# A change to a kernel

A Trainium2 kernel in raw Bass. Each change is traced through the code before it is run; then its result is given, and at the end why.

## The inputs

From the reference program:

~~~python
kernel_name = 'mk_macaron_d1_jaxref_r8_4e8ae1'
~~~

The reference program's inputs, by name, type and shape:

~~~text
L0_attn_x: float32 [4, 512, 128]
L0_attn_in_proj_w: float32 [512, 128]
L0_attn_conv_w: float32 [256, 1, 4]
L0_attn_conv_b: float32 [256]
L0_attn_x_proj_w: float32 [40, 256]
L0_attn_dt_proj_w: float32 [256, 8]
L0_attn_dt_proj_b: float32 [256]
L0_attn_A_log: float32 [256, 16]
L0_attn_D: float32 [256]
L0_attn_out_proj_w: float32 [128, 256]
L0_ffn_gate_w: float32 [8, 128]
L0_ffn_w1: float32 [8, 512, 128]
L0_ffn_w2: float32 [8, 128, 512]
L0_ffn_w3: float32 [8, 512, 128]
~~~

## The kernel

This version passes the check below. Parts that the changes do not touch are left out, as marked.

~~~python
from contextlib import ExitStack
import concourse.bass as bass
from concourse import mybir
B, L, H = 4, 512, 128
TILES = L // 128
F, E = 512, 8
FC = F // 128
DI, DS, DC, DR = 256, 16, 4, 8
DH = DI // 128
LN_EPS = 1e-5
JITTER = 2 * 0.01
BC_ROWS = 96
RING_A = 4
STATE_POSITIONS = 2.0
POOL_CHUNKS = (0, 1, 2, 3)
RING_Q = 4
RING_H = 5
def schedule():
    between = {}
    def put(at, *steps):
        between.setdefault(int(at), []).extend(steps)
    def gates(kind, b, at):
        put(at, ("stats", kind, b))
        put(at + 1, ("norm", kind, b))
        put(at + 3, ("turn", kind, b))
        put(at + 4, ("gate", kind, b))
        put(at + 6, ("weigh", kind, b))
        put(at + 8, ("gate_turn", kind, b))
    put(0, ("gate", "in", 0))
    put(2, ("weigh", "in", 0))
    put(4, ("gate_turn", "in", 0))
    for b in range(1, B):
        gates("in", b, 12 * b)
    def mixer(b, at, free):
        put(at, ("post", 1, b), ("stats", "mid", b))
        put(at + 1, ("norm", "mid", b))
        put(at + 3, ("turn", "mid", b))
        at = max(at + 4, free - 1)
        put(at, ("in_proj", b, 0))
        put(at + 1, ("in_proj", b, 1), ("conv", b))
        put(at + 2, ("in_proj", b, 2))
        put(at + 3, ("conv_silu", b), ("in_proj", b, 3))
        put(at + 4, ("x_dbl", b))
        put(at + 5, ("dt_proj", b, 0))
        put(at + 6, ("dt_proj", b, 1))
        put(at + 7, ("sp_one", b))
        put(at + 8, ("softplus", b))
        at += 9
        put(at, ("decays", b, 0))
        put(at, ("drive", b, 0))
        at += 1
        for s in range(DS):
            x = at + s * STATE_POSITIONS
            if s % 2 == 0 and s + 2 < DS:
                put(x + 1, ("decays", b, s // 2 + 1))
            put(x, ("scan", b, s, 0))
            put(x + STATE_POSITIONS / 3, ("scan", b, s, 1))
            if s + 1 < DS:
                put(x + 2 * STATE_POSITIONS / 3, ("drive", b, s + 1))
            put(x + 2 * STATE_POSITIONS / 3, ("read", b, s))
        at = int(at + DS * STATE_POSITIONS) + 1
        put(at, ("out_proj", b))
        gates("out", b, at)
        return at, at + 9
    steps, jobs = [("stats", "in", 0), ("norm", "in", 0), ("split", 0), ("turn", "in", 0)], []
    left = {1: [(1, b, e) for b in range(B) for e in range(E)],
            2: [(2, b, e) for b in range(B) for e in range(E)]}
    at, free, ready = 0, 0, {}
    owed = []
    def pay(n):
        for _ in range(min(n, len(owed))):
            steps.append(owed.pop(0))
    while left[1] or left[2]:
        k = len(jobs)
        can = left[2] and ready.get(left[2][0][1], 10 ** 9) <= at
# ... lines 76 to 79 left out
        else:
            pay(FC + 1)
            for p in sorted(p for p in between if p <= at):
                steps += between.pop(p)
            at += 1
            continue
        jobs.append(job)
        for f in range(FC):
            if job[:2] == (1, 0) and f == 0 and job[2] + 1 < E:
                steps.append(("split", job[2] + 1))
            steps.append(("up", k, f))
            pay(2 if f == 2 else 1)
            for p in sorted(p for p in between if p <= at):
                steps += between.pop(p)
            at += 1
        owed += [("down", k, 0), ("down", k, 1), ("spread", k), ("down", k, 2), ("down", k, 3)]
        if job[2] == E - 1:
            if job[0] == 1:
                free, ready[job[1]] = mixer(job[1], at + FC, free)
            else:
                put(at + FC, ("post", 2, job[1]))
    pay(FC + 1)
    for p in sorted(between):
        steps += between[p]
    return steps, jobs
def macaron_kernel(nc: bass.Bass, x, w13, w2, gate, in_proj, vecs, a_log, x_proj, dt_proj, out_proj,
                   ident, pick, rank, out):
    fp32, fp32r, bf16 = mybir.dt.float32, mybir.dt.float32r, mybir.dt.bfloat16
    ALU, ACT, AX = mybir.AluOpType, mybir.ActivationFunctionType, mybir.AxisListType
    STEPS, JOBS = schedule()
    SCRATCH_STAGES = ("turn", "gate", "gate_turn", "spread", "post", "in_proj", "x_dbl", "dt_proj",
                      "out_proj")
    USE, NORM, GATE, HALVED = {}, {}, {}, {}
    for step in STEPS:
        if step[0] in SCRATCH_STAGES:
# ... lines 115 to 121 left out
    LAST_JOB = {(ffn, b): k for k, (ffn, b, e) in enumerate(JOBS)}
    ADDS = [sum(1 for j in JOBS[:k + 1] if j[2]) for k in range(len(JOBS))]
    POSTS = [s for s in STEPS if s[0] == "post"]
    ctx = ExitStack()
    with ctx:
        def sb(name, shape, dt=fp32):
            return ctx.enter_context(nc.sbuf_tensor(name, shape, dt))
        def bank(name, shape=(128, 512), dt=fp32):
            return ctx.enter_context(nc.psum_tensor(name, list(shape), dt))
        def sem(name):
            return ctx.enter_context(nc.semaphore(name))
# ... lines 133 to 139 left out
        vec = sb("vec", [128, DH, DC + 3])
# ... lines 141 to 147 left out
        pick_bf = sb("pick_bf", [128, 40], bf16)
# ... lines 149 to 151 left out
        stats = sb("stats", [128, TILES, 6])
# ... lines 153 to 160 left out
        spread = sb("spread", [128, 2, L])
        scaled = sb("scaled", [128, 2, L])
        ysum = sb("ysum", [128, 2, L])
        GT = TILES
# ... lines 165 to 175 left out
        xs = sb("xs", [128, DH, DC - 1 + L])
# ... lines 177 to 181 left out
        drive = sb("drive", [128, DH, L])
        state = sb("state", [128, DH, L])
        prod = sb("prod", [128, 2, DH, L])
        decay = sb("decay", [128, RING_A, DH * L])
        bc = sb("bc", [BC_ROWS, L], bf16)
        staged = decay
        dt_relu, sp_exp, sp_one, sp_ln = drive, state, prod[:, 0], prod[:, 1]
        tanh_u = state
        bc_rest = prod[0:BC_ROWS, 0, 0, :]
        dt_low = prod[0:DR, 0, 1, :]
        bc_mid = prod[:, 1, 0, :].bitcast(bf16)[0:BC_ROWS, 0:L]
        ps_a = [bank(f"ps_a{i}") for i in range(2)]
        ps_b = [bank(f"ps_b{i}") for i in range(2)]
        ps_down = bank("ps_down")
        ps_B = bank("ps_B")
        ps_C = bank("ps_C")
        scratch = bank("scratch")
# ... lines 199 to 214 left out
        scratch_read = sem("scratch_read")
# ... lines 216 to 228 left out
        conv_done = sem("conv_done")
        tanh_u_done = sem("tanh_u_done")
        u_done = sem("u_done")
        tanh_z = sem("tanh_z")
        dt_low_done = sem("dt_low_done")
        bc_hi_done = sem("bc_hi_done")
        bc_done = sem("bc_done")
        sp_exp_done = sem("sp_exp_done")
# ... lines 237 to 239 left out
        mamba_set = sem("mamba_set")
        decay_done = sem("decay_done")
        B_done = sem("B_done")
        drive_done = sem("drive_done")
        scan_done = sem("scan_done")
        C_done = sem("C_done")
        prod_done = sem("prod_done")
        y_added = sem("y_added")
        gated = sem("gated")
        dve_chain = sem("dve_chain")
        pool_chain = sem("pool_chain")
        EARLY, LATE = 4, 6
        block = ctx.enter_context(nc.Block())
        def rows(name, b):
            return res[:, b * TILES:(b + 1) * TILES, :]
        def tile(ap, j):
            return ap[:, j * 128:(j + 1) * 128]
        def pool_chunks(n):
            return sum(1 for g in range(n % FC) if g in POOL_CHUNKS) + n // FC * len(POOL_CHUNKS)
        def h_is_done(engine, g):
            if g % FC in POOL_CHUNKS:
                engine.wait_ge(h_pool_done, pool_chunks(g + 1))
            else:
                engine.wait_ge(h_dve_done, g + 1 - pool_chunks(g + 1))
# ... lines 264 to 267 left out
            def load_w13(e):
                if e >= RING_A:
                    sp.wait_ge(w_lo_done, e - RING_A + 1)
                sp.dma_start(staged[:, e % RING_A, :], w13[:, e, :]).then_inc(w13_in[e % RING_A], 16)
# ... lines 272 to 294 left out
            def stats_(kind, b):
                n = NORM["norm", kind, b]
                pool.wait_ge(norm_stats, n + 1)
                nc.gpsimd.tensor_scalar(rstd[:, n % 2, :], mv[:, n % 2, :, 1], LN_EPS, None, ALU.add).then_inc(pool_chain, 1)
                chain[0] += 1
                pool.wait_ge(pool_chain, chain[0])
                nc.gpsimd.tensor_tensor(rstd[:, n % 2, :], rstd[:, n % 2, :], mhalf[:, :], ALU.pow).then_inc(norm_rstd, 1)
            def up(k, f):
                if f not in POOL_CHUNKS:
                    return
                g = k * FC + f
                pool.wait_ge(b_copied, pool_chunks(g + 1))
                pool.wait_ge(q_done, g + 1)
                nc.gpsimd.tensor_tensor(h[:, g % RING_H, :], h[:, g % RING_H, :], act[:, g % RING_Q, :],
                                        ALU.mult).then_inc(h_pool_done, 1)
            def down(k, f):
                ffn, b, e = JOBS[k]
                if f < FC - 1 or e == 0:
                    return
                n = ADDS[k]
                pool.wait_ge(scaled_done, k + 1)
                if n > 1:
                    pool.wait_ge(added, n - 1)
                nc.gpsimd.tensor_tensor(ysum[:, ffn - 1, :], ysum[:, ffn - 1, :], scaled[:, n % 2, :],
                                        ALU.add).then_inc(added, 1)
            def read(b, s):
                n = b * DS + s
                pool.wait_ge(prod_done, n + 1)
                if n:
                    pool.wait_ge(y_added, n)
                nc.gpsimd.tensor_tensor(y[:, :, :], y[:, :, :], prod[:, n % 2], ALU.add).then_inc(y_added, 1)
# ... lines 326 to 330 left out
        def _(sc):
# ... lines 332 to 338 left out
            def split(e):
                sc.wait_ge(w13_in[e % RING_A], 16 * (e // RING_A + 1))
                nc.scalar.activation(w13_hi[:, e, :], staged[:, e % RING_A, :], ACT.Copy).then_inc(w_hi_done, 1)
                if e == 1:
                    sc.wait_ge(late_in, 16 * LATE)
                    nc.scalar.activation(a_neg[:, :, :], a_neg[:, :, :], ACT.Exp).then_inc(a_exp, 1)
            def turn(kind, b):
                n = USE["turn", kind, b]
                sc.wait_ge(scratch_ready, n + 1)
                if kind == "mid":
                    nc.scalar.activation(xm[:, :], scratch[:, :], ACT.Copy).then_inc(scratch_read, 1)
                else:
                    nc.scalar.activation(x_hi[:, b, :], scratch[:, :], ACT.Copy).then_inc(x_hi_done, 1)
            def gate(kind, b):
                n = GATE["gate", kind, b]
                t = TILES
                sc.wait_ge(gate_gap, n + 1)
                nc.scalar.activation(expo[:, :, 0:t, :], gap[:, :, 0:t, :], ACT.Exp, scale=-1.0).then_inc(gate_exp, 1)
            def gate_turn(kind, b):
                sc.wait_ge(scratch_ready, USE["gate_turn", kind, b] + 1)
                nc.scalar.activation(wt[:, b, :], scratch_bf[0:3 * E, 0:L], ACT.Copy).then_inc(scratch_read, 1)
            def up(k, f):
                g = k * FC + f
                sc.wait_ge(up_done, g + 1)
                if g >= RING_Q:
                    h_is_done(sc, g - RING_Q)
                nc.scalar.activation(act[:, g % RING_Q, :], ps_a[g % 2][:, :], ACT.Tanh, scale=0.5).then_inc(act_done, 1)
                if f in POOL_CHUNKS:
                    if g >= RING_H:
                        sc.wait_ge(down_done, g - RING_H + 1)
                    nc.scalar.activation(h[:, g % RING_H, :], ps_b[g % 2][:, :], ACT.Copy).then_inc(b_copied, 1)
            def spread_(k):
                sc.wait_ge(scratch_ready, USE["spread", k] + 1)
                if k >= 2:
                    sc.wait_ge(scaled_done, k - 1)
                nc.scalar.activation(spread[:, k % 2, :], scratch[:, :], ACT.Copy).then_inc(scratch_read, 1)
            def in_proj_(b, i):
                sc.wait_ge(scratch_ready, USE["in_proj", b, i] + 1)
                if i < DH:
                    if b:
                        sc.wait_ge(conv_done, DH * b)
                    nc.scalar.activation(xs[:, i, DC - 1:], scratch[:, :], ACT.Copy).then_inc(scratch_read, 1)
                else:
                    if b:
                        sc.wait_ge(gated, b)
                    nc.scalar.activation(silu_z[:, i - DH, :], scratch[:, :], ACT.Tanh, scale=0.5).then_inc(tanh_z, 1)
            def conv_(b):
                if b:
                    sc.wait_ge(prod_done, DS * b)
                for i in range(DH):
                    sc.wait_ge(conv_done, DH * b + i + 1)
                    nc.scalar.activation(tanh_u[:, i, :], u[:, i, :], ACT.Tanh, scale=0.5).then_inc(tanh_u_done, 1)
            def x_dbl(b):
                sc.wait_ge(scratch_ready, USE["x_dbl", b] + 1)
                if b:
                    sc.wait_ge(y_added, DS * b)
                nc.scalar.activation(dt_low[:, :], scratch[BC_ROWS:BC_ROWS + DR, :], ACT.Copy, scale=0.5).then_inc(dt_low_done, 1)
                if b:
                    sc.wait_ge(B_done, DS * b)
                    sc.wait_ge(C_done, DS * b)
                nc.scalar.activation(bc[:, :], scratch[0:BC_ROWS, :], ACT.Copy, scale=0.5).then_inc(bc_hi_done, 1)
            def dt_proj_(b, i):
                sc.wait_ge(scratch_ready, USE["dt_proj", b, i] + 1)
                bias = vec[:, i, DC + 1:DC + 2]
                nc.scalar.activation(dt_relu[:, i, :], scratch[:, :], ACT.Relu, bias=bias)
                if i:
                    sc.wait_ge(u_done, DH * (b + 1))
                nc.scalar.activation(sp_exp[:, i, :], scratch[:, :], ACT.Abs, bias=bias).then_inc(scratch_read, 1)
                if i == DH - 1:
                    sc.wait_ge(scratch_read, USE["dt_proj", b, i] + 1)
                    nc.scalar.activation(sp_exp[:, :, :], sp_exp[:, :, :], ACT.Exp, scale=-1.0).then_inc(sp_exp_done, 1)
            def sp_one_(b):
                sc.wait_ge(sp_one_done, b + 1)
                nc.scalar.activation(sp_ln, sp_one, ACT.Ln).then_inc(sp_ln_done, 1)
            def decays(b, w):
                sc.wait_ge(dt_done, b + 1)
                if b == 0 and w == 0:
                    sc.wait_ge(w_lo_done, E)
                    sc.wait_ge(a_neg_done, 1)
                for s in (2 * w, 2 * w + 1):
                    n = b * DS + s
                    if n >= RING_A:
                        sc.wait_ge(scan_done, DH * (n - RING_A + 1))
                    for i in range(DH):
                        nc.scalar.activation(decay[:, n % RING_A, i * L:(i + 1) * L], dt[:, i, :], ACT.Exp,
                                             scale=a_neg[:, i, s:s + 1]).then_inc(decay_done, 1)
            stages = {"split": split, "turn": turn, "gate": gate, "gate_turn": gate_turn, "up": up,
                      "spread": spread_, "in_proj": in_proj_, "conv": conv_, "x_dbl": x_dbl,
                      "dt_proj": dt_proj_, "sp_one": sp_one_, "decays": decays}
            for stage, *which in STEPS:
# ... lines 429 to 431 left out
        def _(pe):
            pe.wait_ge(consts_cast, 1)
            def begin(*step):
                n = USE[step]
                if n:
                    pe.wait_ge(scratch_read, n)
                return n
            def turn(kind, b):
                begin("turn", kind, b)
                pe.wait_ge(norm_done, NORM["norm", kind, b] + 1)
                rows_ = xm[:, :].rearrange("p (t h) -> p t h", h=H) if kind == "mid" else normed
                for j in range(TILES):
                    last = nc.tensor.transpose(tile(scratch, j), rows_[:, j, :], eye[:, :])
                last.then_inc(scratch_ready, 1)
            def gate_(kind, b):
                begin("gate", kind, b)
                for j in range(TILES):
                    for n, (xx, gg) in enumerate(((x_hi, gate_hi), (x_hi, gate_lo), (x_lo, gate_hi))):
                        last = nc.tensor.matmul(scratch[:, j * E:(j + 1) * E], tile(xx[:, b, :], j), gg[:, :],
                                                start=(n == 0), stop=(n == 2))
                last.then_inc(scratch_ready, 1)
            def gate_turn(kind, b):
                begin("gate_turn", kind, b)
                pe.wait_ge(gate_done, GATE["gate", kind, b] + 1)
                for j in range(TILES):
                    last = nc.tensor.transpose(tile(scratch_bf[0:3 * E, :], j),
                                               wparts[:, j, :, :].rearrange("p c e -> p (c e)"), eye_bf[:, :])
                last.then_inc(scratch_ready, 1)
# ... lines 460 to 478 left out
            def spread_(k):
                ffn, b, e = JOBS[k]
                begin("spread", k)
                nc.tensor.matmul(scratch[:, :], pick_bf[0:3 * E, 32 + e:33 + e].broadcast_to([3 * E, 128]),
                                 wt[:, b, :], start=True, stop=True).then_inc(scratch_ready, 1)
            def down(k, f):
                ffn, b, e = JOBS[k]
                g = k * FC + f
                if f == 0:
                    if (ffn, b) == (1, 0):
                        pe.wait_ge(w2_in[e], 16)
                    if k:
                        pe.wait_ge(scaled_done, k)
                h_is_done(pe, g)
                nc.tensor.matmul(ps_down[:, :], w2_sb[:, e, f, :], h[:, g % RING_H, :],
                                 start=(f == 0), stop=(f == FC - 1)).then_inc(down_done, 1)
            def post(ffn, b):
                begin("post", ffn, b)
                pe.wait_ge(added, ADDS[LAST_JOB[ffn, b]])
                for j in range(TILES):
                    last = nc.tensor.transpose(tile(scratch, j), tile(ysum[:, ffn - 1, :], j), eye[:, :])
                last.then_inc(scratch_ready, 1)
            def in_proj_(b, i):
                begin("in_proj", b, i)
                if b == 0 and i == 0:
                    pe.wait_ge(late_in, 16 * LATE)
                nc.tensor.matmul(scratch[:, :], tile(in_w, i), xm[:, :], start=True, stop=True).then_inc(scratch_ready, 1)
            def x_dbl(b):
                begin("x_dbl", b)
                pe.wait_ge(u_done, DH * (b + 1))
                for i in range(DH):
                    last = nc.tensor.matmul(scratch[0:BC_ROWS + DR, :], x_w[:, i, :], u[:, i, :],
                                            start=(i == 0), stop=(i == DH - 1))
                last.then_inc(scratch_ready, 1)
            def dt_proj_(b, i):
                begin("dt_proj", b, i)
                pe.wait_ge(dt_low_done, b + 1)
                nc.tensor.matmul(scratch[:, :], tile(dt_w, i), dt_low[:, :], start=True, stop=True)\
                    .then_inc(scratch_ready, 1)
            def drive_(b, s):
                n = b * DS + s
                pe.wait_ge(bc_done, b + 1)
                if n:
                    pe.wait_ge(drive_done, n)
                nc.tensor.matmul(ps_B[:, :], pick_bf[0:BC_ROWS, s:s + 1].broadcast_to([BC_ROWS, 128]), bc[:, :],
                                 start=True, stop=True).then_inc(B_done, 1)
            def read(b, s):
                n = b * DS + s
                if n:
                    pe.wait_ge(prod_done, n)
                nc.tensor.matmul(ps_C[:, :], pick_bf[0:BC_ROWS, DS + s:DS + s + 1].broadcast_to([BC_ROWS, 128]),
                                 bc[:, :], start=True, stop=True).then_inc(C_done, 1)
            def out_proj_(b):
                begin("out_proj", b)
                pe.wait_ge(gated, b + 1)
                for j in range(TILES):
                    for i in range(DH):
                        last = nc.tensor.matmul(tile(scratch, j), tile(y[:, i, :], j), out_w[:, i, :],
                                                start=(i == 0), stop=(i == DH - 1))
                last.then_inc(scratch_ready, 1)
            stages = {"turn": turn, "gate": gate_, "gate_turn": gate_turn, "up": up, "spread": spread_,
                      "down": down, "post": post, "in_proj": in_proj_, "x_dbl": x_dbl, "dt_proj": dt_proj_,
                      "drive": drive_, "read": read, "out_proj": out_proj_}
            for stage, *which in STEPS:
                if stage in stages:
                    stages[stage](*which)
        @block.vector
        def _(dve):
            chain = [0]
            def then(instruction):
                chain[0] += 1
                instruction.then_inc(dve_chain, 1)
                dve.wait_ge(dve_chain, chain[0])
            TT, TS, STT = nc.vector.tensor_tensor, nc.vector.tensor_scalar, nc.vector.scalar_tensor_tensor
# ... lines 553 to 558 left out
            def split(e):
                dve.wait_ge(w_hi_done, e + 1)
                TT(w13_lo[:, e, :], staged[:, e % RING_A, :], w13_hi[:, e, :].bitcast(fp32),
                   ALU.subtract).then_inc(w_lo_done, 1)
                if e == 1:
                    dve.wait_ge(a_exp, 1)
                    TS(a_neg[:, :, :], a_neg[:, :, :], -1.0, None, ALU.mult).then_inc(a_neg_done, 1)
# ... lines 566 to 578 left out
            def norm(kind, b):
# ... lines 580 to 586 left out
                else:
# ... lines 588 to 590 left out
                    if at:
                        dve.wait_ge(scratch_ready, USE[("turn",) + tuple(others[at - 1])] + 1)
                for j in range(TILES):
                    last = TS(dst[:, j, :], xx[:, j, :], mv[:, n % 2, j, 0:1], rstd[:, n % 2, j:j + 1], ALU.subtract, ALU.mult)
                last.then_inc(norm_done, 1)
            def turn(kind, b):
                if kind == "mid":
                    return
                dve.wait_ge(x_hi_done, HALVED["turn", kind, b] + 1)
                TT(x_lo[:, b, :], scratch[:, :], x_hi[:, b, :].bitcast(fp32), ALU.subtract).then_inc(scratch_read, 1)
            def gate_(kind, b):
                n = GATE["gate", kind, b]
                use = USE["gate", kind, b]
                t = TILES
                def each(ap):
                    return ap.unsqueeze(2).broadcast_to([128, t, E])
                sco, siz, tmp, fst = score[:, 0:t, :], keep[:, 1, 0:t, :], gtmp[:, 0:t, :], first[:, 0:t]
                rnk = rank_sb[:, :].unsqueeze(1).broadcast_to([128, t, E])
                dve.wait_ge(scratch_ready, use + 1)
                nc.vector.tensor_copy(sco.rearrange("p t e -> p (t e)"), scratch[:, 0:t * E]).then_inc(scratch_read, 1)
                dve.wait_ge(scratch_read, use + 1)
                STT(siz, sco, -1.0, sco, ALU.mult, ALU.max)
                for i in range(2):
                    m, ht = top[:, i, 0:t], hot[:, i, 0:t, :]
                    src = sco if i == 0 else tmp
                    then(nc.vector.tensor_reduce(m, src, AX.X, ALU.max))
                    TT(gap[:, i, 0:t, :], each(m), sco, ALU.subtract)
                    then(TT(ht, src, each(m), ALU.is_equal))
                    then(TT(ht, ht, rnk, ALU.mult))
                    then(nc.vector.tensor_reduce(fst, ht, AX.X, ALU.max))
                    then(TT(ht, ht, each(fst), ALU.is_equal))
                    if i == 0:
                        then(STT(tmp, ht, -3.0e38, sco, ALU.mult, ALU.add))
                TT(keep[:, 0, 0:t, :], siz, each(top[:, 0, 0:t]), ALU.max)
                last = TT(keep[:, 1, 0:t, :], siz, each(top[:, 1, 0:t]), ALU.max)
                then(last)
                for i in range(2):
                    last = STT(keep[:, i, 0:t, :], keep[:, i, 0:t, :], JITTER, gap[:, i, 0:t, :], ALU.mult, ALU.is_ge)
                then(last)
                for i in range(2):
                    last = TS(gap[:, i, 0:t, :], gap[:, i, 0:t, :], 0.0, None, ALU.max)
                last.then_inc(gate_gap, 1)
                then(TT(keep[:, 1, 0:t, :], keep[:, 1, 0:t, :], hot[:, 0, 0:t, :], ALU.subtract))
# ... lines 634 to 636 left out
                def each(ap):
                    return ap.unsqueeze(2).broadcast_to([128, t, E])
# ... lines 639 to 660 left out
            def up(k, f):
                g = k * FC + f
                dve.wait_ge(act_done, g + 1)
                STT(act[:, g % RING_Q, :], act[:, g % RING_Q, :], 1.0, ps_a[g % 2][:, :], ALU.add, ALU.mult).then_inc(q_done, 1)
                if f in POOL_CHUNKS:
                    return
                if g >= RING_H:
                    dve.wait_ge(down_done, g - RING_H + 1)
                dve.wait_ge(q_done, g + 1)
                TT(h[:, g % RING_H, :], act[:, g % RING_Q, :], ps_b[g % 2][:, :], ALU.mult).then_inc(h_dve_done, 1)
            def down(k, f):
# ... lines 672 to 676 left out
                if e == 0:
                    dst = ysum[:, ffn - 1, :]
                    if b:
                        dve.wait_ge(scratch_ready, USE["post", ffn, b - 1] + 1)
                else:
                    n = ADDS[k]
                    dst = scaled[:, n % 2, :]
                    if n > 2:
                        dve.wait_ge(added, n - 2)
                TT(dst, ps_down[:, :], spread[:, k % 2, :], ALU.mult).then_inc(scaled_done, 1)
            def post(ffn, b):
                dve.wait_ge(scratch_ready, USE["post", ffn, b] + 1)
                xx = rows(res, b).rearrange("p t h -> p (t h)")
                STT(xx, scratch[:, :], 0.25, xx, ALU.mult, ALU.add).then_inc(scratch_read, 1)
            def conv_(b):
                if b:
                    dve.wait_ge(mamba_set, b)
                dve.wait_ge(scratch_read, USE["in_proj", b, DH - 1] + 1)
                for c in range(DC):
                    for i in range(DH):
                        src, tap = xs[:, i, c:c + L], vec[:, i, c:c + 1]
                        if c == 0:
                            last = TS(u[:, i, :], src, tap, vec[:, i, DC:DC + 1], ALU.mult, ALU.add)
                        else:
                            last = STT(u[:, i, :], src, tap, u[:, i, :], ALU.mult, ALU.add)
                        if c == DC - 1:
                            last.then_inc(conv_done, 1)
                    if c < DC - 1:
                        then(last)
            def conv_silu(b):
                for i in range(DH):
                    dve.wait_ge(tanh_u_done, DH * b + i + 1)
                    STT(u[:, i, :], tanh_u[:, i, :], 1.0, u[:, i, :], ALU.add, ALU.mult).then_inc(u_done, 1)
            def in_proj_(b, i):
                if i >= DH:
                    dve.wait_ge(tanh_z, DH * b + i - DH + 1)
                    STT(silu_z[:, i - DH, :], silu_z[:, i - DH, :], 1.0, scratch[:, :], ALU.add,
                        ALU.mult).then_inc(scratch_read, 1)
            def x_dbl(b):
                dve.wait_ge(bc_hi_done, b + 1)
                use = USE["x_dbl", b]
                if b:
                    dve.wait_ge(y_added, DS * b)
                STT(bc_rest[:, :], scratch[0:BC_ROWS, :], 0.5, bc[:, :], ALU.mult, ALU.subtract).then_inc(scratch_read, 1)
                dve.wait_ge(scratch_read, use + 1)
                then(nc.vector.tensor_copy(bc_mid[:, :], bc_rest[:, :]))
                nc.vector.tensor_copy(bc[32:64, :], bc_mid[32:64, :])
                TT(bc[64:96, :], bc_rest[64:96, :], bc_mid[64:96, :], ALU.subtract).then_inc(bc_done, 1)
            def sp_one_(b):
                dve.wait_ge(sp_exp_done, b + 1)
                TS(sp_one, sp_exp[:, :, :], 1.0, None, ALU.add).then_inc(sp_one_done, 1)
            def softplus(b):
                dve.wait_ge(sp_one_done, b + 1)
                STT(sp_exp[:, :, :], sp_one, -1.0, sp_exp[:, :, :], ALU.add, ALU.subtract)
                dve.wait_ge(sp_ln_done, b + 1)
                then(STT(sp_ln, sp_one, 1.0, sp_ln, ALU.is_gt, ALU.mult))
                then(TT(sp_exp[:, :, :], sp_ln, sp_exp[:, :, :], ALU.subtract))
                if b:
                    dve.wait_ge(decay_done, DH * DS * b)
                TT(dt[:, :, :], dt_relu[:, :, :], sp_exp[:, :, :], ALU.add).then_inc(dt_done, 1)
                for i in range(DH):
                    TS(y[:, i, :], u[:, i, :], vec[:, i, DC + 2:DC + 3], 0.5, ALU.mult, ALU.mult)
                dve.wait_ge(dt_done, b + 1)
                STT(dtu[:, :, :], dt[:, :, :], 0.5, u[:, :, :], ALU.mult, ALU.mult).then_inc(mamba_set, 1)
            def drive_(b, s):
                n = b * DS + s
                dve.wait_ge(B_done, n + 1)
                if s == 0:
                    dve.wait_ge(mamba_set, b + 1)
                else:
                    dve.wait_ge(scan_done, DH * n)
                TT(drive[:, :, :], dtu[:, :, :], ps_B[:, :].unsqueeze(1).broadcast_to([128, DH, L]),
                   ALU.mult).then_inc(drive_done, 1)
            def scan(b, s, i):
                n = b * DS + s
                dve.wait_ge(decay_done, DH * n + i + 1)
                dve.wait_ge(drive_done, n + 1)
                if n:
                    dve.wait_ge(prod_done, n)
                nc.vector.tensor_tensor_scan(state[:, i, :], decay[:, n % RING_A, i * L:(i + 1) * L], drive[:, i, :],
                                             0.0, ALU.mult, ALU.add).then_inc(scan_done, 1)
            def read(b, s):
                n = b * DS + s
                dve.wait_ge(C_done, n + 1)
                dve.wait_ge(scan_done, DH * (n + 1))
                if n >= 2:
                    dve.wait_ge(y_added, n - 1)
                TT(prod[:, n % 2], state[:, :, :], ps_C[:, :].unsqueeze(1).broadcast_to([128, DH, L]),
                   ALU.mult).then_inc(prod_done, 1)
            def out_proj_(b):
                dve.wait_ge(y_added, DS * (b + 1))
                STT(y[:, :, :], y[:, :, :], 0.5, silu_z[:, :, :], ALU.mult, ALU.mult).then_inc(gated, 1)
                dve.wait_ge(scratch_ready, USE["out_proj", b] + 1)
                xx = rows(res, b).rearrange("p t h -> p (t h)")
                TT(xx, scratch[:, :], xx, ALU.add).then_inc(scratch_read, 1)
            stages = {"split": split, "stats": stats_, "norm": norm, "turn": turn, "gate": gate_,
                      "weigh": weigh, "up": up, "down": down,
                      "post": post, "in_proj": in_proj_, "conv": conv_, "conv_silu": conv_silu, "x_dbl": x_dbl,
                      "sp_one": sp_one_, "softplus": softplus, "drive": drive_, "scan": scan, "read": read, "out_proj": out_proj_}
            for stage, *which in STEPS:
                if stage in stages:
                    stages[stage](*which)
def kernel(L0_attn_x, L0_attn_in_proj_w, L0_attn_conv_w, L0_attn_conv_b, L0_attn_x_proj_w, L0_attn_dt_proj_w,
# ... lines 780 to 784 left out
    def halves(a):
        a = np.asarray(a)
        return a.reshape(DH, 128, -1).transpose(1, 0, 2)
# ... lines 788 to 794 left out
    arrays = {
# ... lines 796 to 808 left out
        "rank": np.tile(np.arange(E, 0, -1, dtype=np.float32), (128, 1)),
# ... lines 810 to 812 left out
    args = [nc.dram_tensor(name, a.shape, mybir.dt.from_np(a.dtype), kind="ExternalInput").ap()
            for name, a in arrays.items()]
    out = nc.dram_tensor("out", (B * L, H), mybir.dt.float32, kind="ExternalOutput").ap()
# ... lines 816 to 819 left out
~~~

## The check

Each version is built for the chip and then run in the instruction-level simulator with its race detector on. The run must end, and the outputs must be finite and agree with the reference within bounds. A version can fail by a data race, a semaphore race, a deadlock, NaN or inf, wrong values, a read of memory that it has not written, or a refusal by the build. The simulator fills memory that was never written with NaN and refuses most reads of bytes that still belong to an earlier tile.

## Change 1, to the kernel above

~~~diff
--- before.py
+++ after.py
@@ -12,6 +12,9 @@
 BC_ROWS = 96
 RING_A = 4
 STATE_POSITIONS = 2.0
+NORM_LAG, POST_LAG, READY_LAG = 2, 1, 4
+SCRATCH_STAGES = ("turn", "gate", "gate_turn", "spread", "post", "in_proj", "x_dbl", "dt_proj", "out_proj")
+READ_LATER = ("turn", "gate", "post", "in_proj", "x_dbl", "out_proj")
 POOL_CHUNKS = (0, 1, 2, 3)
 RING_Q = 4
 RING_H = 5
@@ -21,55 +24,71 @@
         between.setdefault(int(at), []).extend(steps)
     def gates(kind, b, at):
         put(at, ("stats", kind, b))
-        put(at + 1, ("norm", kind, b))
-        put(at + 3, ("turn", kind, b))
-        put(at + 4, ("gate", kind, b))
-        put(at + 6, ("weigh", kind, b))
-        put(at + 8, ("gate_turn", kind, b))
+        put(at + NORM_LAG, ("norm", kind, b))
+        put(at + NORM_LAG + 1, ("turn", kind, b))
+        put(at + NORM_LAG + 3, ("gate", kind, b))
+        put(at + NORM_LAG + 6, ("weigh", kind, b))
+        put(at + NORM_LAG + 8, ("gate_turn", kind, b))
     put(0, ("gate", "in", 0))
     put(2, ("weigh", "in", 0))
     put(4, ("gate_turn", "in", 0))
     for b in range(1, B):
         gates("in", b, 12 * b)
     def mixer(b, at, free):
-        put(at, ("post", 1, b), ("stats", "mid", b))
-        put(at + 1, ("norm", "mid", b))
-        put(at + 3, ("turn", "mid", b))
-        at = max(at + 4, free - 1)
+        at += POST_LAG
+        put(at, ("post", 1, b))
+        put(at + 1, ("stats", "mid", b))
+        put(at + 1 + NORM_LAG, ("norm", "mid", b))
+        put(at + 2 + NORM_LAG, ("turn", "mid", b))
+        at += 3 + NORM_LAG
         put(at, ("in_proj", b, 0))
-        put(at + 1, ("in_proj", b, 1), ("conv", b))
-        put(at + 2, ("in_proj", b, 2))
-        put(at + 3, ("conv_silu", b), ("in_proj", b, 3))
-        put(at + 4, ("x_dbl", b))
-        put(at + 5, ("dt_proj", b, 0))
-        put(at + 6, ("dt_proj", b, 1))
-        put(at + 7, ("sp_one", b))
-        put(at + 8, ("softplus", b))
-        at += 9
-        put(at, ("decays", b, 0))
-        put(at, ("drive", b, 0))
-        at += 1
+        put(at + 1, ("in_proj", b, 1))
+        put(at + 2, ("conv", b, 0))
+        put(at + 3, ("conv", b, 1))
+        put(at + 5, ("conv_silu", b))
+        put(at + 6, ("x_dbl", b))
+        at = max(at + 8, free + 1)
+        put(at, ("dt_proj", b, 0))
+        put(at + 1, ("dt_proj", b, 1))
+        put(at + 2, ("sp_one", b))
+        put(at + 3, ("sp_rest", b))
+        put(at + 4, ("sp_sum", b), ("decays", b, 0), ("B", b, 0), ("mamba_set", b))
+        put(at + 5, ("drive", b, 0), ("B", b, 1))
+        put(at + 8, ("in_proj", b, 2))
+        put(at + 9, ("in_proj", b, 3))
+        at += 6
         for s in range(DS):
             x = at + s * STATE_POSITIONS
             if s % 2 == 0 and s + 2 < DS:
                 put(x + 1, ("decays", b, s // 2 + 1))
-            put(x, ("scan", b, s, 0))
+            put(x, ("C", b, s), ("scan", b, s, 0))
             put(x + STATE_POSITIONS / 3, ("scan", b, s, 1))
             if s + 1 < DS:
                 put(x + 2 * STATE_POSITIONS / 3, ("drive", b, s + 1))
+            if s + 2 < DS:
+                put(x + 2 * STATE_POSITIONS / 3, ("B", b, s + 2))
             put(x + 2 * STATE_POSITIONS / 3, ("read", b, s))
-        at = int(at + DS * STATE_POSITIONS) + 1
-        put(at, ("out_proj", b))
-        gates("out", b, at)
-        return at, at + 9
-    steps, jobs = [("stats", "in", 0), ("norm", "in", 0), ("split", 0), ("turn", "in", 0)], []
+        at = int(at + DS * STATE_POSITIONS)
+        put(at + 1, ("gate_y", b))
+        put(at + 2, ("out_proj", b))
+        gates("out", b, at + 3)
+        return at, at + 3 + NORM_LAG + READY_LAG
+    steps, jobs, late = [], [], []
     left = {1: [(1, b, e) for b in range(B) for e in range(E)],
             2: [(2, b, e) for b in range(B) for e in range(E)]}
     at, free, ready = 0, 0, {}
     owed = []
+    def emit(*new):
+        for step in new:
+            if late and step[0] in SCRATCH_STAGES:
+                steps.append(late.pop())
+            steps.append(step)
+            if step[0] in READ_LATER and step[:2] != ("turn", "mid"):
+                late.append(("read_" + step[0],) + step[1:])
     def pay(n):
         for _ in range(min(n, len(owed))):
-            steps.append(owed.pop(0))
+            emit(owed.pop(0))
+    emit(("stats", "in", 0), ("norm", "in", 0), ("split", 0), ("turn", "in", 0))
     while left[1] or left[2]:
         k = len(jobs)
         can = left[2] and ready.get(left[2][0][1], 10 ** 9) <= at
@@ -80,35 +99,39 @@
         else:
             pay(FC + 1)
             for p in sorted(p for p in between if p <= at):
-                steps += between.pop(p)
+                emit(*between.pop(p))
             at += 1
             continue
         jobs.append(job)
         for f in range(FC):
             if job[:2] == (1, 0) and f == 0 and job[2] + 1 < E:
-                steps.append(("split", job[2] + 1))
-            steps.append(("up", k, f))
+                emit(("split", job[2] + 1))
+            if (job[0], job[1], f) == (1, 0, 0) or job[2] == 0 and f == 0:
+                while late:
+                    steps.append(late.pop())
+            emit(("up", k, f))
+            while late:
+                steps.append(late.pop())
             pay(2 if f == 2 else 1)
             for p in sorted(p for p in between if p <= at):
-                steps += between.pop(p)
+                emit(*between.pop(p))
             at += 1
         owed += [("down", k, 0), ("down", k, 1), ("spread", k), ("down", k, 2), ("down", k, 3)]
         if job[2] == E - 1:
             if job[0] == 1:
                 free, ready[job[1]] = mixer(job[1], at + FC, free)
             else:
-                put(at + FC, ("post", 2, job[1]))
+                put(at + FC + POST_LAG, ("post", 2, job[1]))
     pay(FC + 1)
     for p in sorted(between):
-        steps += between[p]
+        emit(*between[p])
+    steps += late
     return steps, jobs
 def macaron_kernel(nc: bass.Bass, x, w13, w2, gate, in_proj, vecs, a_log, x_proj, dt_proj, out_proj,
                    ident, pick, rank, out):
     fp32, fp32r, bf16 = mybir.dt.float32, mybir.dt.float32r, mybir.dt.bfloat16
     ALU, ACT, AX = mybir.AluOpType, mybir.ActivationFunctionType, mybir.AxisListType
     STEPS, JOBS = schedule()
-    SCRATCH_STAGES = ("turn", "gate", "gate_turn", "spread", "post", "in_proj", "x_dbl", "dt_proj",
-                      "out_proj")
     USE, NORM, GATE, HALVED = {}, {}, {}, {}
     for step in STEPS:
         if step[0] in SCRATCH_STAGES:
@@ -183,13 +206,12 @@
         state = sb("state", [128, DH, L])
         prod = sb("prod", [128, 2, DH, L])
         decay = sb("decay", [128, RING_A, DH * L])
-        bc = sb("bc", [BC_ROWS, L], bf16)
+        bc = sb("bc", [BC_ROWS, 2, L], bf16)
         staged = decay
         dt_relu, sp_exp, sp_one, sp_ln = drive, state, prod[:, 0], prod[:, 1]
-        tanh_u = state
-        bc_rest = prod[0:BC_ROWS, 0, 0, :]
-        dt_low = prod[0:DR, 0, 1, :]
-        bc_mid = prod[:, 1, 0, :].bitcast(bf16)[0:BC_ROWS, 0:L]
+        tanh_u = xs[:, :, DC - 1:]
+        bc_rest = xs[0:BC_ROWS, 0, DC - 1:]
+        dt_low = xs[0:DR, 1, DC - 1:]
         ps_a = [bank(f"ps_a{i}") for i in range(2)]
         ps_b = [bank(f"ps_b{i}") for i in range(2)]
         ps_down = bank("ps_down")
@@ -376,33 +398,30 @@
                 sc.wait_ge(scratch_ready, USE["in_proj", b, i] + 1)
                 if i < DH:
                     if b:
-                        sc.wait_ge(conv_done, DH * b)
+                        sc.wait_ge(bc_done, b)
+                        sc.wait_ge(scratch_read, USE["dt_proj", b - 1, DH - 1] + 1)
                     nc.scalar.activation(xs[:, i, DC - 1:], scratch[:, :], ACT.Copy).then_inc(scratch_read, 1)
                 else:
                     if b:
                         sc.wait_ge(gated, b)
                     nc.scalar.activation(silu_z[:, i - DH, :], scratch[:, :], ACT.Tanh, scale=0.5).then_inc(tanh_z, 1)
-            def conv_(b):
-                if b:
-                    sc.wait_ge(prod_done, DS * b)
-                for i in range(DH):
-                    sc.wait_ge(conv_done, DH * b + i + 1)
-                    nc.scalar.activation(tanh_u[:, i, :], u[:, i, :], ACT.Tanh, scale=0.5).then_inc(tanh_u_done, 1)
+            def conv_(b, i):
+                sc.wait_ge(conv_done, DH * b + i + 1)
+                nc.scalar.activation(tanh_u[:, i, :], u[:, i, :], ACT.Tanh, scale=0.5).then_inc(tanh_u_done, 1)
             def x_dbl(b):
                 sc.wait_ge(scratch_ready, USE["x_dbl", b] + 1)
-                if b:
-                    sc.wait_ge(y_added, DS * b)
                 nc.scalar.activation(dt_low[:, :], scratch[BC_ROWS:BC_ROWS + DR, :], ACT.Copy, scale=0.5).then_inc(dt_low_done, 1)
-                if b:
-                    sc.wait_ge(B_done, DS * b)
-                    sc.wait_ge(C_done, DS * b)
-                nc.scalar.activation(bc[:, :], scratch[0:BC_ROWS, :], ACT.Copy, scale=0.5).then_inc(bc_hi_done, 1)
+                if b >= 2:
+                    sc.wait_ge(B_done, DS * (b - 1))
+                    sc.wait_ge(C_done, DS * (b - 1))
+                nc.scalar.activation(bc[:, b % 2, :], scratch[0:BC_ROWS, :], ACT.Copy, scale=0.5).then_inc(bc_hi_done, 1)
             def dt_proj_(b, i):
                 sc.wait_ge(scratch_ready, USE["dt_proj", b, i] + 1)
                 bias = vec[:, i, DC + 1:DC + 2]
+                if b:
+                    sc.wait_ge(scan_done, DH * DS * b)
+                    sc.wait_ge(prod_done, DS * b)
                 nc.scalar.activation(dt_relu[:, i, :], scratch[:, :], ACT.Relu, bias=bias)
-                if i:
-                    sc.wait_ge(u_done, DH * (b + 1))
                 nc.scalar.activation(sp_exp[:, i, :], scratch[:, :], ACT.Abs, bias=bias).then_inc(scratch_read, 1)
                 if i == DH - 1:
                     sc.wait_ge(scratch_read, USE["dt_proj", b, i] + 1)
@@ -515,19 +534,19 @@
                 pe.wait_ge(dt_low_done, b + 1)
                 nc.tensor.matmul(scratch[:, :], tile(dt_w, i), dt_low[:, :], start=True, stop=True)\
                     .then_inc(scratch_ready, 1)
-            def drive_(b, s):
+            def spread_B(b, s):
                 n = b * DS + s
                 pe.wait_ge(bc_done, b + 1)
                 if n:
                     pe.wait_ge(drive_done, n)
-                nc.tensor.matmul(ps_B[:, :], pick_bf[0:BC_ROWS, s:s + 1].broadcast_to([BC_ROWS, 128]), bc[:, :],
+                nc.tensor.matmul(ps_B[:, :], pick_bf[0:BC_ROWS, s:s + 1].broadcast_to([BC_ROWS, 128]), bc[:, b % 2, :],
                                  start=True, stop=True).then_inc(B_done, 1)
-            def read(b, s):
+            def spread_C(b, s):
                 n = b * DS + s
                 if n:
                     pe.wait_ge(prod_done, n)
                 nc.tensor.matmul(ps_C[:, :], pick_bf[0:BC_ROWS, DS + s:DS + s + 1].broadcast_to([BC_ROWS, 128]),
-                                 bc[:, :], start=True, stop=True).then_inc(C_done, 1)
+                                 bc[:, b % 2, :], start=True, stop=True).then_inc(C_done, 1)
             def out_proj_(b):
                 begin("out_proj", b)
                 pe.wait_ge(gated, b + 1)
@@ -538,7 +557,7 @@
                 last.then_inc(scratch_ready, 1)
             stages = {"turn": turn, "gate": gate_, "gate_turn": gate_turn, "up": up, "spread": spread_,
                       "down": down, "post": post, "in_proj": in_proj_, "x_dbl": x_dbl, "dt_proj": dt_proj_,
-                      "drive": drive_, "read": read, "out_proj": out_proj_}
+                      "B": spread_B, "C": spread_C, "out_proj": out_proj_}
             for stage, *which in STEPS:
                 if stage in stages:
                     stages[stage](*which)
@@ -593,12 +612,10 @@
                 for j in range(TILES):
                     last = TS(dst[:, j, :], xx[:, j, :], mv[:, n % 2, j, 0:1], rstd[:, n % 2, j:j + 1], ALU.subtract, ALU.mult)
                 last.then_inc(norm_done, 1)
-            def turn(kind, b):
-                if kind == "mid":
-                    return
+            def read_turn(kind, b):
                 dve.wait_ge(x_hi_done, HALVED["turn", kind, b] + 1)
                 TT(x_lo[:, b, :], scratch[:, :], x_hi[:, b, :].bitcast(fp32), ALU.subtract).then_inc(scratch_read, 1)
-            def gate_(kind, b):
+            def read_gate(kind, b):
                 n = GATE["gate", kind, b]
                 use = USE["gate", kind, b]
                 t = TILES
@@ -684,56 +701,59 @@
                     if n > 2:
                         dve.wait_ge(added, n - 2)
                 TT(dst, ps_down[:, :], spread[:, k % 2, :], ALU.mult).then_inc(scaled_done, 1)
-            def post(ffn, b):
+            def read_post(ffn, b):
                 dve.wait_ge(scratch_ready, USE["post", ffn, b] + 1)
                 xx = rows(res, b).rearrange("p t h -> p (t h)")
                 STT(xx, scratch[:, :], 0.25, xx, ALU.mult, ALU.add).then_inc(scratch_read, 1)
-            def conv_(b):
-                if b:
+            def conv_(b, i):
+                if b and i == 0:
                     dve.wait_ge(mamba_set, b)
-                dve.wait_ge(scratch_read, USE["in_proj", b, DH - 1] + 1)
+                dve.wait_ge(scratch_read, USE["in_proj", b, i] + 1)
                 for c in range(DC):
-                    for i in range(DH):
-                        src, tap = xs[:, i, c:c + L], vec[:, i, c:c + 1]
-                        if c == 0:
-                            last = TS(u[:, i, :], src, tap, vec[:, i, DC:DC + 1], ALU.mult, ALU.add)
-                        else:
-                            last = STT(u[:, i, :], src, tap, u[:, i, :], ALU.mult, ALU.add)
-                        if c == DC - 1:
-                            last.then_inc(conv_done, 1)
-                    if c < DC - 1:
+                    src, tap = xs[:, i, c:c + L], vec[:, i, c:c + 1]
+                    if c == 0:
+                        last = TS(u[:, i, :], src, tap, vec[:, i, DC:DC + 1], ALU.mult, ALU.add)
+                    else:
+                        last = STT(u[:, i, :], src, tap, u[:, i, :], ALU.mult, ALU.add)
+                    if c == DC - 1:
+                        last.then_inc(conv_done, 1)
+                    else:
                         then(last)
             def conv_silu(b):
                 for i in range(DH):
                     dve.wait_ge(tanh_u_done, DH * b + i + 1)
                     STT(u[:, i, :], tanh_u[:, i, :], 1.0, u[:, i, :], ALU.add, ALU.mult).then_inc(u_done, 1)
-            def in_proj_(b, i):
+            def read_in_proj(b, i):
                 if i >= DH:
                     dve.wait_ge(tanh_z, DH * b + i - DH + 1)
                     STT(silu_z[:, i - DH, :], silu_z[:, i - DH, :], 1.0, scratch[:, :], ALU.add,
                         ALU.mult).then_inc(scratch_read, 1)
-            def x_dbl(b):
+            def read_x_dbl(b):
                 dve.wait_ge(bc_hi_done, b + 1)
-                use = USE["x_dbl", b]
+                STT(bc_rest[:, :], scratch[0:BC_ROWS, :], 0.5, bc[:, b % 2, :], ALU.mult, ALU.subtract)\
+                    .then_inc(scratch_read, 1)
+                dve.wait_ge(scratch_read, USE["x_dbl", b] + 1)
+                nc.vector.tensor_copy(bc[32:64, b % 2, :], bc_rest[32:64, :])
+                then(nc.vector.tensor_copy(bc[64:96, b % 2, :], bc_rest[64:96, :]))
+                TT(bc[64:96, b % 2, :], bc_rest[64:96, :], bc[64:96, b % 2, :], ALU.subtract).then_inc(bc_done, 1)
+            def sp_one_(b):
+                dve.wait_ge(sp_exp_done, b + 1)
                 if b:
                     dve.wait_ge(y_added, DS * b)
-                STT(bc_rest[:, :], scratch[0:BC_ROWS, :], 0.5, bc[:, :], ALU.mult, ALU.subtract).then_inc(scratch_read, 1)
-                dve.wait_ge(scratch_read, use + 1)
-                then(nc.vector.tensor_copy(bc_mid[:, :], bc_rest[:, :]))
-                nc.vector.tensor_copy(bc[32:64, :], bc_mid[32:64, :])
-                TT(bc[64:96, :], bc_rest[64:96, :], bc_mid[64:96, :], ALU.subtract).then_inc(bc_done, 1)
-            def sp_one_(b):
-                dve.wait_ge(sp_exp_done, b + 1)
                 TS(sp_one, sp_exp[:, :, :], 1.0, None, ALU.add).then_inc(sp_one_done, 1)
-            def softplus(b):
+            def sp_rest(b):
                 dve.wait_ge(sp_one_done, b + 1)
                 STT(sp_exp[:, :, :], sp_one, -1.0, sp_exp[:, :, :], ALU.add, ALU.subtract)
+            def sp_sum(b):
                 dve.wait_ge(sp_ln_done, b + 1)
                 then(STT(sp_ln, sp_one, 1.0, sp_ln, ALU.is_gt, ALU.mult))
                 then(TT(sp_exp[:, :, :], sp_ln, sp_exp[:, :, :], ALU.subtract))
                 if b:
                     dve.wait_ge(decay_done, DH * DS * b)
                 TT(dt[:, :, :], dt_relu[:, :, :], sp_exp[:, :, :], ALU.add).then_inc(dt_done, 1)
+            def mamba_set_(b):
+                if b:
+                    dve.wait_ge(gated, b)
                 for i in range(DH):
                     TS(y[:, i, :], u[:, i, :], vec[:, i, DC + 2:DC + 3], 0.5, ALU.mult, ALU.mult)
                 dve.wait_ge(dt_done, b + 1)
@@ -763,16 +783,18 @@
                     dve.wait_ge(y_added, n - 1)
                 TT(prod[:, n % 2], state[:, :, :], ps_C[:, :].unsqueeze(1).broadcast_to([128, DH, L]),
                    ALU.mult).then_inc(prod_done, 1)
-            def out_proj_(b):
+            def gate_y(b):
                 dve.wait_ge(y_added, DS * (b + 1))
                 STT(y[:, :, :], y[:, :, :], 0.5, silu_z[:, :, :], ALU.mult, ALU.mult).then_inc(gated, 1)
+            def read_out_proj(b):
                 dve.wait_ge(scratch_ready, USE["out_proj", b] + 1)
                 xx = rows(res, b).rearrange("p t h -> p (t h)")
                 TT(xx, scratch[:, :], xx, ALU.add).then_inc(scratch_read, 1)
-            stages = {"split": split, "stats": stats_, "norm": norm, "turn": turn, "gate": gate_,
-                      "weigh": weigh, "up": up, "down": down,
-                      "post": post, "in_proj": in_proj_, "conv": conv_, "conv_silu": conv_silu, "x_dbl": x_dbl,
-                      "sp_one": sp_one_, "softplus": softplus, "drive": drive_, "scan": scan, "read": read, "out_proj": out_proj_}
+            stages = {"split": split, "stats": stats_, "norm": norm, "read_turn": read_turn, "read_gate": read_gate,
+                      "weigh": weigh, "up": up, "down": down, "read_post": read_post, "read_in_proj": read_in_proj,
+                      "conv": conv_, "conv_silu": conv_silu, "read_x_dbl": read_x_dbl, "sp_one": sp_one_,
+                      "sp_rest": sp_rest, "sp_sum": sp_sum, "mamba_set": mamba_set_, "drive": drive_, "scan": scan,
+                      "read": read, "gate_y": gate_y, "read_out_proj": read_out_proj}
             for stage, *which in STEPS:
                 if stage in stages:
                     stages[stage](*which)
~~~

### Trace

1. Hunks in diff order.
 - Constants: adds `NORM_LAG, POST_LAG, READY_LAG = 2, 1, 4`, a global `SCRATCH_STAGES`, and `READ_LATER`.
 - `schedule()`: new lags. `drive` and `read` gain separate PE steps `B` and `C`; `conv` is split per half; `softplus` becomes `sp_rest`, `sp_sum`, `mamba_set`; `out_proj` is preceded by `gate_y`.
 - `emit` and `late`: for each `READ_LATER` step, a `read_...` step is appended later.
 - Main loop: `late` is flushed before the first `up` of some jobs and after every `up`.
 - Buffers: `bc` becomes `[BC_ROWS, 2, L]`; `tanh_u`, `bc_rest`, `dt_low` move into `xs`; `bc_mid` goes.
 - ScalarE: the waits of `in_proj_`, `conv_`, `x_dbl`, `dt_proj_` change. The ScalarE `stages` table is untouched.
 - PE: `spread_B` and `spread_C`, with `bc[:, b % 2, :]`.
 - VectorE: `turn`, `gate_`, `post`, `in_proj_`, `x_dbl` and the scratch read of `out_proj_` become `read_...` stages; `conv_`, softplus and `gate_y` are split.

2. Names. The global `SCRATCH_STAGES` replaces the local one with the same members, and `USE` is still filled from steps in that tuple. `read_...` names are not in it, so use numbers count only the writers. Lines 115 to 121 are left out, but their loop header and first test are printed. This closes.

3. `xs` as `tanh_u`. ScalarE writes `tanh_u[:, i, :]` after `sc.wait_ge(conv_done, DH * b + i + 1)`, and `conv_done` is on the last tap of half i. Columns 0 to 2, the padding, are not touched. For b = 1 the new write to `xs` waits `bc_done` 1 and the `scratch_read` of `dt_proj(0, 1)`. The first covers the last `bc_rest` read, the second the `dt_low` matmuls. The `conv_silu` read of `tanh_u` is covered because PE `x_dbl` waits `u_done`. Closed by `sc.wait_ge(scratch_read, USE["dt_proj", b - 1, DH - 1] + 1)`.

4. `bc` ring. At b = 2, slot 0 is rewritten after `B_done` 16 and `C_done` 16, which are all 16 states of b = 0. At b = 3, slot 1 waits for 32. In `read_x_dbl`, rows 64:96 receive the bf16 copy, `then(...)` waits for it, and the subtract reads it in place. Operands share start partition 64. Legal and ordered.

5. `dt_relu` aliases `drive`, and `sp_exp` aliases `state`. For b ≥ 1 `dt_proj_` waits `scan_done` 32b and `prod_done` 16b, covering readers of both. `sp_one` aliases `prod[:, 0]` and now waits `y_added` 16b before its write. Closed by that wait in `sp_one_`.

6. Now `emit` by hand from the start. `emit(("stats","in",0), ("norm","in",0), ("split",0), ("turn","in",0))` leaves `late = [read_turn in 0]`. Job (1, 0, 0), f = 0: `split 1` is emitted, the condition `(1, 0, 0)` flushes `read_turn`, then `up(0, 0)` is emitted. The next flush is empty, and `pay(1)` has nothing owed. Then entries with p <= 0 are emitted: `put(0, ("gate", "in", 0))`. Now `late = [read_gate in 0]`, and `at = 1`. Lines 76 to 79 choose the job, but only FFN 1 can be ready at `at = 0`, since `ready` is empty; `left[1]` starts with (1, 0, 0).

7. f = 1 of the same job. The split condition needs f == 0. The flush condition needs f == 0 in both arms, so nothing is flushed. `emit(("up", 0, 1))`: "up" is not in `SCRATCH_STAGES`, so `late` is not popped. Only after it does `while late: steps.append(late.pop())` run. The list therefore reads:
   `up(0,0)`, `gate(in,0)`, `up(0,1)`, `read_gate(in,0)`.

8. Question: does any engine stop at `gate` for something in `read_gate`? ScalarE keeps `"gate": gate` in its stages, whose body begins `sc.wait_ge(gate_gap, n + 1)` with n = 0, so it needs `gate_gap` = 1. The printed increment is `last.then_inc(gate_gap, 1)` in the VectorE function now named `read_gate`. Its table entry is `"read_gate": read_gate`, and `"gate"` is no longer a VectorE stage. Three lines are left out after ScalarE's loop header; the diff does not change them, and the table is keyed by step name as on the other engines.

9. Follow each queue.
 - ScalarE: `up(0,0)` gives `act_done` 1 and `b_copied` 1. Then `gate(in,0)` waits for `gate_gap` 1. `up(0,1)` is behind it in ScalarE's program.
 - VectorE: `up(0,0)` waits `act_done` 1 and passes. Then `up(0,1)`: `dve.wait_ge(act_done, g + 1)` with g = 1 waits for 2. `read_gate(in,0)` is behind it.
 - `act_done` 2 comes only from ScalarE's `up(0,1)`: `nc.scalar.activation(act[:, g % RING_Q, :], ..., ACT.Tanh, scale=0.5).then_inc(act_done, 1)`.
 So ScalarE waits for VectorE's `read_gate`, VectorE is held before it in `up(0,1)`, and that waits for ScalarE's `up(0,1)` behind the gate. Each engine has one instruction stream of its own and ScalarE's and VectorE's queues are strict FIFO, as the Trainium skill states, so neither wait can be passed over. The cycle is closed.

10. Could another route free it? The only semaphore values involved are `gate_gap` 1 and `act_done` 2. PE can do `gate` and later `up` work as far as its waits allow, but increments neither. GpSimd increments `h_pool_done`, `q_done` being VectorE's. In the old schedule VectorE ran its whole `gate_` at the `gate` step, before `up(0,1)`, so `gate_gap` came first; the move behind `up` removes that order.

11. Do the other `READ_LATER` stages have the same shape? ScalarE's `turn`, `in_proj_` and `x_dbl` wait only for `scratch_ready` and older values, and VectorE's read follows them, so none of them waits for its own step's delayed read. `post` and `out_proj` have no ScalarE stage. Only `gate` has ScalarE waiting on its own step's delayed read. With later gates the same order arises whenever an `up` is emitted between `gate` and the flush.

12. The `B` and `C` steps. `B(0,1)` waits `drive_done` 1 from `drive(0,0)`, placed just before it; `C(b,s)` waits `prod_done` n from the earlier `read`. No cycle there, and these lie far after the first stop.

13. Weighing. Buffer moves and rings close by printed waits. The one fault is certain on every timing: at the first routing gate ScalarE and VectorE wait on each other, with values `gate_gap` 0 and `act_done` 1. It is met early, before any output, and nothing found precedes it. The forecast is a deadlock; the residual doubt is the hidden body of ScalarE's step loop.

Verdict before the run: it deadlocks (chance of passing: 4 in 100).

### Result

The version deadlocked.

~~~text
DeadlockException: Deadlock detected!
simulate(): machine quiescent with 25 timeline(s) still parked — deadlock:
  core 0 I-1287: parked on SemWait { wait: SyncWait { sync_type: semaphore, id: 130, ant_name: Some("gate_gap"), wait_mode: sem_ge_imm, wait_value: Some(1), wait_reg: None }, receive_overhead_ns: 8 }
  core 0 I-3210: parked on SemWait { wait: SyncWait { sync_type: semaphore, id: 136, ant_name: Some("q_done"), wait_mode: sem_ge_imm, wait_value: Some(2), wait_reg: None }, receive_overhead_ns: 12 }
  core 0 I-6677: parked on SemWait { wait: SyncWait { sync_type: semaphore, id: 134, ant_name: Some("act_done"), wait_mode: sem_ge_imm, wait_value: Some(2), wait_reg: None }, receive_overhead_ns: 7 }
[cut]
~~~

## Trying a fix

Step 9 found this cycle: `gate_gap` 1 parks ScalarE's gate, `act_done` 2 parks VectorE's `up(0,1)`, and `q_done` 2 parks PE behind it. ScalarE's gate must follow `read_gate`. Idle passes emit no `up`, so they need their own flush.

~~~diff
--- before.py
+++ after.py
@@ -101,4 +101,6 @@
             for p in sorted(p for p in between if p <= at):
                 emit(*between.pop(p))
+            while late:
+                steps.append(late.pop())
             at += 1
             continue
@@ -442,5 +444,5 @@
                         nc.scalar.activation(decay[:, n % RING_A, i * L:(i + 1) * L], dt[:, i, :], ACT.Exp,
                                              scale=a_neg[:, i, s:s + 1]).then_inc(decay_done, 1)
-            stages = {"split": split, "turn": turn, "gate": gate, "gate_turn": gate_turn, "up": up,
+            stages = {"split": split, "turn": turn, "read_gate": gate, "gate_turn": gate_turn, "up": up,
                       "spread": spread_, "in_proj": in_proj_, "conv": conv_, "x_dbl": x_dbl,
                       "dt_proj": dt_proj_, "sp_one": sp_one_, "decays": decays}
~~~

ScalarE now runs `up(0,1)` before its gate, so `act_done` reaches 2 and VectorE can reach `read_gate`. `weigh` stays later in the list. The idle flush only brings reads forward and adds no semaphore count. The remaining risk is a second fault the early stop hid, likely in the left-out waits of `norm` around the later `in_proj` steps or in the job choice. Chance of passing: 66 in 100.

The patched version passed the check.

The run confirms that moving ScalarE's gate behind `read_gate` cures the stop; the patched version was not run on a chip. It gives up no part of the change. PE's wait for `q_done` 2, which the try lists under step 9, comes from the message and not from that step; it follows from the stop and is no part of the cycle. The try's "they need their own flush" is not shown: whether the schedule reaches an idle pass rests on the left-out job choice. If it does, the delayed read only comes earlier, with less deferral.

## Why change 1 failed

The rule that decides the case comes from the code and the Trainium skill: each engine has its own instruction stream, and the ScalarE and VectorE queues are strict FIFO. A wait can therefore never be met if an increment that it needs stands, in its own engine's stream, behind a wait that in turn depends on the first one.

Before the change, VectorE ran `gate_` at the `gate` step itself, ahead of either engine's `up(0,1)`. A chip would hang as well; not run.

The trace in hindsight. Step 9 decided it and holds, with the step order worked out in steps 6 and 7. Step 1's "for each `READ_LATER` step" leaves out that `emit` exempts `("turn", "mid")`.

Step 8 leaned on the unprinted body of ScalarE's step loop, and step 13 kept that as its doubt. The result settles it: the loop does run `gate` at that step. Step 6 also passed over the unprinted job choice, reasoning that `ready` is empty at the start; the result agrees.

Step 11's claim that only `gate` has ScalarE waiting on its own step's delayed read fits the patched version, where that is the one table key changed. The added flush in idle passes answers a doubt that no step raised, and the failing run did not show that fault.

To carry over. When a shared step list is changed so that one engine's half of a stage moves to a later step, check every other engine's table for a function still at the old step that waits on a semaphore the moved half increments, and look at which steps now lie between.
